# A change to a kernel

A Trainium2 kernel in raw Bass. Each change is traced through the code before it is run; then its result is given, and at the end why.

## The inputs

From the reference program:

~~~python
kernel_name = 'mk_gnn_preln_d1_gnn_r8_6d69e6'
~~~

The reference program's inputs, by name, type and shape:

~~~text
x: float32 [6250, 64]
src: int32 [200000]
dst: int32 [200000]
edge_attr_8: float32 [200000, 8]
L0_gnn_pp_W1: float32 [64, 64]
L0_gnn_pp_b1: float32 [64]
L0_gnn_pp_W2: float32 [64, 64]
L0_gnn_pp_b2: float32 [64]
L0_gnn_pi_W1: float32 [128, 64]
L0_gnn_pi_b1: float32 [64]
L0_gnn_pi_W2: float32 [64, 64]
L0_gnn_pi_b2: float32 [64]
L0_gnn_pi_W3: float32 [64, 512]
L0_gnn_ii_W1: float32 [64, 64]
L0_gnn_ii_b1: float32 [64]
L0_gnn_ii_W2: float32 [64, 64]
L0_gnn_ii_b2: float32 [64]
~~~

## The kernel

This version passes the check below. Parts that the changes do not touch are left out, as marked.

~~~python
from contextlib import ExitStack
import numpy as np
import concourse.bass as bass
from concourse import mybir
def program(nc, x, src, dst, edge_attr, pp_W1, pp_b1, pp_W2, pp_b2, pi_W1, pi_b1, pi_W2, pi_b2, pi_W3,
            ii_W1, ii_b1, ii_W2, ii_b2, out, u_tab, v_tab, loc_tab):
    f32, i32, u32, bf16 = mybir.dt.float32, mybir.dt.int32, mybir.dt.uint32, mybir.dt.bfloat16
    ALU, ACT, AX = mybir.AluOpType, mybir.ActivationFunctionType, mybir.AxisListType
    N, D = x.shape
    E, NB = edge_attr.shape
    P = 128
    EPS = 1e-5
    NPP = 50
    NP = N // NPP
    PAIRS = NPP // 2
    CHUNKS = [(q, min(4, PAIRS - q)) for q in range(0, PAIRS, 4)]
    NC = len(CHUNKS)
    HALF = 24
    X_CUTS = [0, 8, 24, 50]
    ON_ACT = (5, 6)
    SHARES = (slice(0, 112), slice(112, NP))
    TILES = 4
    GE = P * TILES
    FULL = E // GE
    PART = (E - FULL * GE) // TILES
    NG = FULL + 1
    RB = 4
    RQ = -(-NG // RB)
    W = P // 3
    BW = 512
    NBLK = -(-N // BW)
    F = NB * D
    FC = F // P
    NBT = TILES * NB
    QT = P // TILES
    UR = 8
    VR = 4
    HR = 4
    BR = 8
    BT = 4
    PIECE = 16
    PIECES = -(-FULL // PIECE)
    LD = 8
    UN = UR
    EARLY = N // 5 * 4
    EPP, LPP = EARLY // NP, (N - EARLY) // NP
    SLICE = 7
    BATCHES = -(-EPP // SLICE)
    LATE_G = NG - 33
    Y_STEP = LATE_G + 6
    LOOP_END = Y_STEP // UN * UN
    TURN = NG - 4
    assert EPP * NP == EARLY and LPP * NP == N - EARLY and LPP == 10 and Y_STEP + 4 * BATCHES < NG + 4
    assert NP * NPP == N and PART * TILES + FULL * GE == E and F == FC * P and NG <= PIECE * PIECES
    assert 3 * NB <= QT == 32 and UN % BR == 0 and 2 * D == P and RQ <= P
    ctx = ExitStack()
    with ctx:
        def sb(name, shape, dt=f32):
            return ctx.enter_context(nc.sbuf_tensor(name, shape, dt))
        def sem(name):
            return ctx.enter_context(nc.semaphore(name))
        def sems(name, n):
            return [sem(f"{name}{i}") for i in range(n)]
        x_sb = sb("x_sb", [NP, NPP * D])
        basis = sb("basis", [P, NG * NBT])
        src_e = sb("src_e", [P, NG * TILES], i32)
        loc_e = sb("loc_e", [P, NG * TILES])
        dst_e = loc_e[:, :].bitcast(i32)
        base_row = sb("base_row", [1, NG], i32)
        acc_all = sb("acc_all", [P, NBLK * BW])
        acc = acc_all[0:D + 1, :]
        ident = sb("ident", [P, P])
        ident_b = sb("ident_b", [P, P], bf16)
        iota_f = sb("iota_f", [P, BW])
        iota_i = sb("iota_i", [P, 2], i32)
        iota_p = sb("iota_p", [P, 3])
        iota_8 = sb("iota_8", [P, 1])
        spread = sb("spread", [P, NB, D], bf16)
        g_sb = sb("g_sb", [P, FC, D])
        w_out = sb("w_out", [D + 1, D])
        z_bias = sb("z_bias", [P, 1])
        s_bias = sb("s_bias", [P, 1])
        fast = sb("fast", [1, 1], i32)
        u_rows = sb("u_rows", [P, UR, TILES, D])
        v_win = sb("v_win", [3 * W, VR, D], bf16)
        loc_bc = sb("loc_bc", [P, VR, GE], bf16)
        hot_t = sb("hot_t", [3 * W, 2, GE], bf16)
        hot = sb("hot", [P, HR, TILES, W])
        st_sb = sb("st_sb", [P, 2, GE])
        b_parts = sb("b_parts", [P, 2 * PIECE, TILES, QT], bf16)
        b_rest = sb("b_rest", [P, PIECE, TILES, NB])
        bt_sb = sb("bt_sb", [P, BR, P], bf16)
        o_sb = sb("o_sb", [P, 2, FC, GE])
        tt_sb = sb("tt_sb", [P, 2, 2 * P])
        t_sb = sb("t_sb", [P, 2, TILES, D + 1])
        idx_u = sb("idx_u", [P, TILES], i32)
        idx_v = sb("idx_v", [P, TILES], i32)
        v_rows = sb("v_rows", [P, TILES, 3, D], bf16)
        s_sb = sb("s_sb", [P, TILES, D])
        dcur = sb("dcur", [P, TILES])
        dhot = sb("dhot", [P, TILES])
        hot_blk = o_sb[:, 1, :, :]
        w1 = sb("w1", [P, P])
        b1col = sb("b1col", [P, 1])
        p2 = sb("p2", [D, D])
        iw1 = sb("iw1", [D, D])
        wraw = sb("wraw", [D, 3, D])
        w3 = sb("w3", [D, D * NB])
        wt = sb("wt", [D, 3, D])
        a12 = sb("a12", [D, 2, D])
        w3t = sb("w3t", [D, F])
        b2col = sb("b2col", [D, 1])
        pb1col = sb("pb1col", [D, 1])
        b2row = sb("b2row", [1, D])
        uvw = sb("uvw", [P, 2, P])
        stats = sb("stats", [NP, 7, NPP])
        rowst = sb("rowst", [RQ, 5, RB])
        span1 = sb("span1", [1, 2])
        ones1 = sb("ones1", [1, P])
        zero1 = sb("zero1", [P, 1])
        dst_raw = sb("dst_raw", [RQ, RB, GE], i32)
        loc_rows = sb("loc_rows", [RQ, RB, TILES, P], bf16)
        a_t = acc_all[:, 0:PAIRS * NP]
        def v_part(c):
            start = PAIRS * NP + 12 * D * c if c < 4 else 12 * D * (c - 4)
            return acc_all[0:NP, start:start + 3 * D * CHUNKS[c][1]].bitcast(bf16).rearrange(
                "p (i w d) -> p i w d", w=3, d=D)
        h_t = st_sb[:, :, 0:4 * NP]
        u_out = basis[0:NP, 8 * PIECE * NBT:8 * PIECE * NBT + NPP * D].rearrange("p (i d) -> p i d", d=D)
        v_rest = loc_bc[0:NP].rearrange("p r e -> p (r e)").bitcast(f32).rearrange("p (r i d) -> p r i d", r=2, d=D)
        node_area = o_sb[0:NP, :, :, :].rearrange("p a c e -> p (a c e)")
        xn = node_area[:, 0:NPP * D].rearrange("p (i d) -> p i d", d=D)
        bn = node_area[:, NPP * D:NPP * (D + 6)].rearrange("p (i s) -> p i s", s=6)
        spread_ps = ctx.enter_context(nc.psum_tensor("spread_ps", [P, TILES, FC * P], f32))
        bank = [spread_ps[:, i, :] for i in range(TILES)] + [
            ctx.enter_context(nc.psum_tensor(f"bank{i}", [P, 512], f32))[:, :] for i in range(TILES, 8)]
        s_ps = [bank[4][:, 0:2 * P], bank[5][:, 0:2 * P]]
        z_ps, t_ps = bank[6][:, 0:2 * P], bank[6][:, 2 * P:2 * P + TILES * D]
        seg_ps = bank[7][0:D + 1, 0:W]
        y_area = bank[7][0:NP, D:D + SLICE * D]
        blk_ps = bank[7][0:D + 1, :]
        x_in = sems("x_in", len(X_CUTS) - 1)
        w1_in = sem("w1_in")
        w2_in = sem("w2_in")
        weights_in = sem("weights_in")
        padded = sem("padded")
        consts = sem("consts")
        rows_in = sem("rows_in")
        first = sem("first")
        var_made = sem("var_made")
        sq_done = sem("sq_done")
        scales = sem("scales")
        normed_v = sem("normed_v")
        normed_a = sem("normed_a")
        wprep_pe = sem("wprep_pe")
        wprep_act = sem("wprep_act")
        made = sem("made")
        ht_ps_ready = sem("ht_ps_ready")
        ht_ready = sem("ht_ready")
        a_ps_ready = sem("a_ps_ready")
        a_ready = sem("a_ready")
        u_ps_ready = sem("u_ps_ready")
        u_ready = sem("u_ready")
        u_stored = sem("u_stored")
        v_ps_ready = sem("v_ps_ready")
        v_first = sem("v_first")
        v_rested = sem("v_rested")
        v_second = sem("v_second")
        v_ready = sem("v_ready")
        v_stored = sem("v_stored")
        rows_done = sem("rows_done")
        loc_made = sem("loc_made")
        loc_stored = sem("loc_stored")
        starts_ps = sem("starts_ps")
        flag_ready = sem("flag_ready")
        base_read = sem("base_read")
        loc_ps = sem("loc_ps")
        acc_zero = sem("acc_zero")
        held = sem("held")
        ld = sems("ld", LD)
        last_in = sem("last_in")
        cols_in = sem("cols_in")
        u_in = sems("u_in", UR)
        v_in = sems("v_in", VR)
        loc_in = sems("loc_in", VR)
        part1 = sem("part1_")
        part1r = sem("part1r")
        part2 = sem("part2_")
        part3 = sem("part3_")
        loc_ready = sem("loc_ready")
        hot_t_ready = sem("hot_t_ready")
        hot_ready = sem("hot_ready")
        s_ready = sem("s_ready")
        st_ready = sem("st_ready")
        turned = sem("turned")
        spread_ready = sem("spread_ready")
        o_ready = sem("o_ready")
        z_ready = sem("z_ready")
        tt_ready = sem("tt_ready")
        t_ps_ready = sem("t_ps_ready")
        t_ready = sem("t_ready")
        seg_ready = sem("seg_ready")
        acc_done = sem("acc_done")
        g_idx = sem("g_idx")
        g_rows = sem("g_rows")
        g_s = sem("g_s")
        g_ps = sem("g_ps")
        g_turned = sem("g_turned")
        g_st = sem("g_st")
        g_spread = sem("g_spread")
        g_o = sem("g_o")
        g_z = sem("g_z")
        g_tt = sem("g_tt")
        g_tps = sem("g_tps")
        g_t = sem("g_t")
        g_hot = sem("g_hot")
        g_seg = sem("g_seg")
        acc_ready = sem("acc_ready")
        y_ps = sem("y_ps")
        y_ready = sem("y_ready")
        x_again = sem("x_again")
        stored = sem("stored")
        block = ctx.enter_context(nc.Block())
        def nodes_of(c):
            q0, n = CHUNKS[c]
            return slice(2 * q0, 2 * (q0 + n)), 2 * n
        def ld_count(k):
            return 32 * (k // LD + 1)
        N_WEIGHTS = 8
        STEPS = range(NG + 5)
        def slices_of(b):
            return range(SLICE * b, min(SLICE * b + SLICE, EPP))
        def has(g):
            return 0 <= g < NG
        def store_late(eng, b, some):
            cols = slice(b * LPP // 2 * D, (b + 1) * LPP // 2 * D)
            ol = out[EARLY:N, :].rearrange("(p i) d -> p (i d)", i=LPP)
            eng.dma_start(ol[some, cols], x_sb[some, EPP * D:][:, cols]).then_inc(stored, 16)
        @block.sync
        def _(sp):
# ... lines 241 to 250 left out
            def cut_of(k):
                return slice(k * PIECE, min((k + 1) * PIECE, FULL))
            def load_src(k):
                sp.dma_start(src_to[:, cut_of(k), :], ids(src)[:, cut_of(k), :]).then_inc(ld[k % LD], 16)
            def load_basis(k):
                sp.dma_start(bv[:, cut_of(k), :], edges[:, cut_of(k), :]).then_inc(ld[k % LD], 16)
            def load_last():
                sp.dma_start(src_e[0:PART, FULL * TILES:], rest(src)).then_inc(last_in, 16)
                sp.dma_start(basis[0:PART, FULL * NBT:], edge_attr[FULL * GE:E, :].rearrange(
                    "(p j) b -> p (j b)", j=TILES)).then_inc(last_in, 16)
            col = lambda v: v.rearrange("(p a) -> p a", a=1)
            row = lambda v: v.rearrange("(a d) -> a d", a=1)
            twice = lambda v: v.rearrange("(a p c) -> a p c", a=1, c=1).to_broadcast([2, D, 1])
            for dest, source in [
                (b2col[:], col(pp_b2)), (pb1col[:], col(pi_b1)), (b2row[:], row(pi_b2)), (w3[:], pi_W3),
# ... lines 266 to 304 left out
            def load_x():
                sides = [(0, EPP, x[0:EARLY, :]), (EPP, NPP, x[EARLY:N, :])]
                for lo, hi, of in sides:
                    for some in SHARES:
                        sp.dma_start(x_sb[some, lo * D:hi * D], of.rearrange("(p i) d -> p (i d)", i=hi - lo)[some, :]
                                     ).then_inc(x_again, 16)
            oe = out[0:EARLY, :].rearrange("(p i) d -> p (i d)", i=EPP)
            def store_early(lo, hi):
                cols = slice(lo * D, hi * D)
                for some in SHARES:
                    sp.dma_start(oe[some, cols], x_sb[some, cols]).then_inc(stored, 16)
            def store_rest():
                sp.wait_ge(y_ready, BATCHES)
                store_early(4 * SLICE, EPP)
                for b in range(2):
                    sp.wait_ge(y_ready, BATCHES + b + 1)
                    store_late(sp, b, SHARES[0])
                sp.wait_ge(stored, 128)
            with sp.If(is_fast):
                store_v()
                for n in range(NG):
                    if has(n):
                        g = n
                        k = g // PIECE + 2
                        if g % PIECE == 0 and k < PIECES:
                            if k >= LD:
                                sp.wait_ge(part1, k - LD + 1)
# ... lines 332 to 337 left out
                        if g == NG - 6:
                            sp.wait_ge(y_ready, 4)
                            store_early(0, 4 * SLICE)
                        start = sp.value_load(base_row[0:1, g:g + 1], min_val=0, max_val=N - W)
                        if g >= VR:
                            sp.wait_ge(hot_t_ready, g - VR + 1)
                        sp.dma_start(loc_bc[0:3 * W, g % VR, :], loc_tab[g:g + 1, :].to_broadcast(
                            [3 * W, GE])).then_inc(loc_in[g % VR], 16)
                        if g >= VR:
# ... lines 347 to 350 left out
            with sp.Else():
# ... lines 352 to 362 left out
                sp.wait_ge(y_ready, 4)
                store_early(0, 4 * SLICE)
                store_rest()
        @block.gpsimd
        def _(pool):
            nc.gpsimd.memset(w1[:], 0.0)
            nc.gpsimd.memset(dst_raw[:, RB - 1, :], N)
            pool.drain().then_inc(padded, 1)
            nc.gpsimd.memset(ident[:], 0.0)
            pool.drain()
            nc.gpsimd.affine_select(out=ident[:], in_=ident[:], compare_op=ALU.not_equal, fill=1.0, base=0,
                                    pattern=[[-1, P]], channel_multiplier=1)
# ... lines 375 to 377 left out
            nc.gpsimd.iota(iota_i[:, 0:1], pattern=[[0, 1]], base=0, channel_multiplier=1)
            pool.drain().then_inc(consts, 1)
            nc.gpsimd.iota(iota_f[:], pattern=[[1, BW]], base=0, channel_multiplier=0,
                           allow_small_or_imprecise_dtypes=True)
            nc.gpsimd.memset(b_parts[:], 0.0)
# ... lines 383 to 385 left out
            nc.gpsimd.memset(dst_e[:, FULL * TILES:], N)
            pool.drain().then_inc(consts, 1)
            pool.wait_ge(flag_ready, 1)
            is_fast = pool.value_load(fast[0:1, 0:1], min_val=0, max_val=1)
# ... lines 390 to 422 left out
        def _(act):
            twice = lambda v: v.rearrange("(a p c) -> a p c", a=1, c=1).to_broadcast([2, D, 1])
            for dest, source in [
                (wraw[:, 0, :], pp_W2), (wraw[:, 1:3, :], pi_W1.rearrange("(h k) d -> k h d", h=2)),
# ... lines 427 to 433 left out
            def root(h):
                i = (slice(0, HALF), slice(HALF, NPP))[h]
                act.wait_ge(var_made, h + 1)
                nc.scalar.activation(stats[:, 4, i], stats[:, 3, i], ACT.Sqrt).then_inc(sq_done, 1)
            def norm(c, h):
                act.wait_ge(scales, h + 1)
                i, n = nodes_of(c)
                for k in range(i.start, i.stop):
                    last = nc.scalar.activation(xn[:, k, :], x3[:, k, :], ACT.Identity, bias=stats[:, 6, k:k + 1],
                                                scale=stats[:, 5, k:k + 1])
                last.then_inc(normed_a, 1)
            def relu(c):
                n = CHUNKS[c][1] * NP
                act.wait_ge(ht_ps_ready, c + 1)
                if c >= 2:
                    act.wait_ge(a_ps_ready, c - 1)
                nc.scalar.activation(h_t[:, c % 2, 0:n], bank[c % 2][:, 0:n], ACT.Relu).then_inc(ht_ready, 1)
            def tanh(c):
                q0, n = CHUNKS[c]
                act.wait_ge(a_ps_ready, c + 1)
                nc.scalar.activation(a_t[:, q0 * NP:(q0 + n) * NP], bank[2 + c % 2][:, 0:n * NP], ACT.Tanh,
                                     bias=b1col[:, 0:1]).then_inc(a_ready, 1)
            act.wait_ge(consts, 1)
# ... lines 457 to 480 left out
            def v_one(c):
                n = 2 * CHUNKS[c][1]
                act.wait_ge(v_ps_ready, c + 1)
                nc.scalar.copy(v_part(c)[:, :, 0, :],
                               bank[c % 4][0:NP, 0:n * D].rearrange("p (i d) -> p i d", d=D)).then_inc(v_first, 1)
            def v_two(c):
                n = 2 * CHUNKS[c][1]
                act.wait_ge(v_rested, c + 1)
                nc.scalar.copy(v_part(c)[:, :, 1, :], v_rest[:, c % 2, 0:n, :]).then_inc(v_second, 1)
            def places(b):
                return nc.scalar.activation(loc_rows[:, b, :, :].rearrange("q a (j e) -> q a j e", j=TILES),
                                            dst_raw[:, b, :].rearrange("q (a e j) -> q a j e", a=TILES, j=TILES),
                                            ACT.Identity, bias=rowst[:, 4, b:b + 1])
            act.wait_ge(rows_done, 1)
            for c in range(NC + 1):
# ... lines 496 to 501 left out
                if c == RB - 1:
                    act.drain().then_inc(loc_made, 1)
                if c == 1:
                    act.wait_ge(wprep_pe, 4)
# ... lines 506 to 511 left out
            act.wait_ge(v_stored, 32 * NC)
            nc.scalar.copy(acc, zero1[0:D + 1, 0:1].to_broadcast([D + 1, NBLK * BW])).then_inc(acc_zero, 1)
            act.wait_ge(flag_ready, 1)
            is_fast = act.value_load(fast[0:1, 0:1], min_val=0, max_val=1)
            def tanh_z(r):
                return nc.scalar.activation(tt_sb[:, r, :], z_ps, ACT.Tanh, bias=z_bias[:, 0:1])
            def copy_t(r):
                return nc.scalar.copy(t_sb[:, r, :, 0:D].rearrange("p (h q) c -> p q h c", h=2),
                                      t_ps.rearrange("p (q h c) -> p q h c", q=2, h=2))
            def copy_st(r):
                tiles = st_sb[:, r, :].rearrange("p (a q j e) -> p j q a e", a=TILES, q=2, j=2)
                for j in range(2):
                    part = slice(j * D, (j + 1) * D)
                    for h in range(2):
                        last = nc.scalar.activation(tiles[h * D:(h + 1) * D, j], s_ps[r][part].rearrange(
                            "p (q a e) -> p q a e", q=2, a=TILES), ACT.Identity, bias=s_bias[part, 0:1])
                return last
            def make_s(n):
                act.wait_ge(s_ready, n + 1)
                if has(n - 2):
                    act.wait_ge(o_ready, n - 1)
                copy_st(n % 2).then_inc(st_ready, 1)
            def make_t(g):
                act.wait_ge(z_ready, g + 1)
                if g >= 2:
                    act.wait_ge(t_ps_ready, g - 1)
                tanh_z(g % 2).then_inc(tt_ready, 1)
                act.wait_ge(t_ps_ready, g + 1)
                if g >= 2:
                    act.wait_ge(seg_ready, g - 1)
                copy_t(g % 2).then_inc(t_ready, 1)
            def store_rest():
                for b in range(2):
                    act.wait_ge(y_ready, BATCHES + b + 1)
                    store_late(act, b, SHARES[1])
            with act.If(is_fast):
                for n in STEPS:
                    if has(n) and n < TURN:
                        make_s(n)
                    if has(n - 2):
                        make_t(n - 2)
                    if has(n) and n >= TURN:
                        make_s(n)
                store_rest()
            with act.Else():
                with act.Fori(0, NG) as g:
                    act.wait_ge(g_ps, g + 1)
                    copy_st(0)
                    act.drain().then_inc(g_st, 1)
                    act.wait_ge(g_z, g + 1)
                    tanh_z(0).then_inc(g_tt, 1)
# ... lines 563 to 566 left out
        def _(dve):
            x3 = x_sb[:, :].rearrange("p (i d) -> p i d", d=D)
            def bn_stats(i):
                for k in i:
                    last = nc.vector.bn_stats(bn[:, k, :], x3[:, k, :])
                return last
            def variance(h):
                i = (slice(0, HALF), slice(HALF, NPP))[h]
                dve.drain()
                nc.vector.tensor_tensor(stats[:, 0, i], bn[:, i, 1], bn[:, i, 4], ALU.add)
                nc.vector.tensor_tensor(stats[:, 1, i], bn[:, i, 1], bn[:, i, 4], ALU.subtract)
                nc.vector.tensor_tensor(stats[:, 2, i], bn[:, i, 2], bn[:, i, 5], ALU.add)
                dve.drain()
                nc.vector.scalar_tensor_tensor(out=stats[:, 1, i], in0=stats[:, 1, i], scalar=0.25,
                                               in1=stats[:, 1, i], op0=ALU.mult, op1=ALU.mult)
                nc.vector.tensor_scalar(stats[:, 2, i], stats[:, 2, i], 1.0 / D, EPS, ALU.mult, ALU.add)
                dve.drain()
                nc.vector.tensor_tensor(stats[:, 3, i], stats[:, 2, i], stats[:, 1, i], ALU.add).then_inc(var_made, 1)
                nc.vector.tensor_scalar(stats[:, 0, i], stats[:, 0, i], 0.5, None, ALU.mult)
            def scale(h):
                i = (slice(0, HALF), slice(HALF, NPP))[h]
                dve.wait_ge(sq_done, h + 1)
                nc.vector.reciprocal(stats[:, 5, i], stats[:, 4, i])
                dve.drain()
                nc.vector.scalar_tensor_tensor(out=stats[:, 6, i], in0=stats[:, 0, i], scalar=-1.0,
                                               in1=stats[:, 5, i], op0=ALU.mult, op1=ALU.mult).then_inc(scales, 1)
            def norm(c):
                i, n = nodes_of(c)
                wide = [NP, n, D]
                nc.vector.tensor_tensor(xn[:, i, :], x3[:, i, :], stats[:, 0, i].unsqueeze(2).to_broadcast(wide),
                                        ALU.subtract)
                dve.drain()
                nc.vector.tensor_tensor(xn[:, i, :], xn[:, i, :], stats[:, 5, i].unsqueeze(2).to_broadcast(wide),
                                        ALU.mult).then_inc(normed_v, 1)
            def u_copy(c):
                i, n = nodes_of(c)
                dve.wait_ge(u_ps_ready, c + 1)
                nc.vector.tensor_copy(u_out[:, i, :], bank[4 + c % 2][0:NP, 0:n * D].rearrange(
                    "p (i d) -> p i d", d=D)).then_inc(u_ready, 1)
            dve.wait_ge(x_in[0], 32)
# ... lines 607 to 624 left out
            nc.vector.tensor_scalar(iota_i[:, 1:2], iota_i[:, 0:1], NB - 1, None, ALU.bitwise_and)
            dve.drain()
            for k in (1, 2):
                nc.vector.tensor_scalar(iota_p[:, k:k + 1], iota_p[:, 0:1], float(k * W), float(W), ALU.is_ge,
                                        ALU.mult)
            nc.vector.tensor_copy(iota_8[:], iota_i[:, 1:2])
            dve.drain()
            nc.vector.tensor_tensor(iota_p[:, 1:2], iota_p[:, 1:2], iota_p[:, 2:3], ALU.add)
            u_copy(0)
            dve.wait_ge(rows_in, 48)
            nc.vector.tensor_reduce(out=rowst[:, 0, :], in_=dst_raw[:], axis=AX.X, op=ALU.min)
            dve.drain()
            nc.vector.tensor_scalar(rowst[:, 2, :], rowst[:, 0, :], float(N - W), None, ALU.min)
            u_copy(1)
            dve.drain()
            nc.vector.tensor_reduce(out=rowst[:, 1, :], in_=dst_raw[:], axis=AX.X, op=ALU.max)
            nc.vector.tensor_scalar(rowst[:, 4, :], rowst[:, 2, :], -1.0, None, ALU.mult)
            u_copy(2)
            dve.drain()
            nc.vector.tensor_reduce(
                out=rowst[FULL - (RB - 1) * RQ:FULL - (RB - 1) * RQ + 1, 1, RB - 1:RB],
                in_=dst_raw[FULL - (RB - 1) * RQ:FULL - (RB - 1) * RQ + 1, RB - 1, 0:E - FULL * GE],
                axis=AX.X, op=ALU.max)
            dve.drain()
            nc.vector.tensor_tensor(rowst[:, 3, :], rowst[:, 1, :], rowst[:, 2, :], ALU.subtract
                                    ).then_inc(rows_done, 1)
            nc.vector.tensor_tensor(iota_p[:, 0:1], iota_p[:, 0:1], iota_p[:, 1:2], ALU.subtract)
            u_copy(3)
            dve.wait_ge(consts, 2)
            nc.vector.tensor_scalar(spread[:], iota_f[:, 0:NB].unsqueeze(2).to_broadcast([P, NB, D]),
                                    iota_8[:, 0:1], None, ALU.is_equal).then_inc(made, 1)
            u_copy(4)
            u_copy(5)
# ... lines 658 to 660 left out
            nc.vector.tensor_reduce(out=span1[:, 1:2], in_=bank[2][0:1, LATE_G:NG], axis=AX.X, op=ALU.min)
            dve.drain()
            nc.vector.tensor_scalar(span1[:, 1:2], span1[:, 1:2], float(EARLY), float(W), ALU.is_lt, ALU.mult)
            dve.drain()
            nc.vector.tensor_tensor(span1[:, 0:1], span1[:, 0:1], span1[:, 1:2], ALU.max)
            dve.drain()
            nc.vector.tensor_scalar(fast[:], span1[:, 0:1], float(W), None, ALU.is_lt).then_inc(flag_ready, 1)
            nc.vector.tensor_copy(base_row[:], bank[2][0:1, 0:NG]).then_inc(base_read, 1)
            dve.wait_ge(flag_ready, 1)
            is_fast = dve.value_load(fast[0:1, 0:1], min_val=0, max_val=1)
            def v_less(c):
                n = 2 * CHUNKS[c][1]
                dve.wait_ge(v_first, c + 1)
                if c >= 2:
                    dve.wait_ge(v_ready, c - 1)
                nc.vector.tensor_tensor(v_rest[:, c % 2, 0:n, :], bank[c % 4][0:NP, 0:n * D].rearrange(
                    "p (i d) -> p i d", d=D), v_part(c)[:, :, 0, :], ALU.subtract).then_inc(v_rested, 1)
            def v_three(c):
                n = 2 * CHUNKS[c][1]
                dve.wait_ge(v_second, c + 1)
                nc.vector.tensor_tensor(v_part(c)[:, :, 2, :], v_rest[:, c % 2, 0:n, :], v_part(c)[:, :, 1, :],
                                        ALU.subtract).then_inc(v_ready, 1)
# ... lines 683 to 687 left out
            def products(r):
                return nc.vector.tensor_tensor(
                    o_sb[:, r, :, :].rearrange("p c (j e) -> p j c e", j=TILES),
                    st_sb[:, r, :].rearrange("p (j e) -> p j e", j=TILES).unsqueeze(2).to_broadcast(
                        [P, TILES, FC, P]),
                    spread_ps[:, :, :].rearrange("p j (c e) -> p j c e", c=FC), ALU.mult)
            def span_of(k):
                return min(PIECE, NG - k * PIECE)
            def parts_of(k):
                return b_parts[:, k % 2 * PIECE:k % 2 * PIECE + span_of(k), :, :]
            def rest_of(k):
                return b_rest[:, 0:span_of(k), :, :]
            def basis_of(k):
                return basis[:, k * PIECE * NBT:(k * PIECE + span_of(k)) * NBT].rearrange(
                    "p (g t b) -> p g t b", t=TILES, b=NB)
            def split_first(k):
                dve.wait_ge(ld[k % LD], ld_count(k))
                if k == PIECES - 1:
                    dve.wait_ge(last_in, 32)
                if k >= 2:
                    dve.wait_ge(turned, (k - 1) * (PIECE // BT))
                nc.vector.tensor_copy(parts_of(k)[:, :, :, 0:NB], basis_of(k)).then_inc(part1, 1)
            def split_less(k):
                dve.wait_ge(part1, k + 1)
                nc.vector.tensor_tensor(rest_of(k), basis_of(k), parts_of(k)[:, :, :, 0:NB], ALU.subtract
                                        ).then_inc(part1r, 1)
            def split_second(k):
                dve.wait_ge(part1r, k + 1)
                nc.vector.tensor_copy(parts_of(k)[:, :, :, NB:2 * NB], rest_of(k)).then_inc(part2, 1)
            def split_third(k):
                dve.wait_ge(part2, k + 1)
                nc.vector.tensor_tensor(parts_of(k)[:, :, :, 2 * NB:3 * NB], rest_of(k),
                                        parts_of(k)[:, :, :, NB:2 * NB], ALU.subtract).then_inc(part3, 1)
            def turn(m):
                g = m * BT
                dve.wait_ge(part3, g // PIECE + 1)
                if g >= BR:
                    dve.wait_ge(spread_ready, g - BR + BT)
                nc.vector.transpose(
                    bt_sb[:, g % BR:g % BR + BT, :].rearrange("p g e -> p (g e)"),
                    b_parts[:, g % (2 * PIECE):g % (2 * PIECE) + BT, :, :].rearrange("p g t q -> p (g t q)")
                ).then_inc(turned, 1)
            def places():
                dve.wait_ge(loc_ps, 1)
                for a in range(TILES):
                    last = nc.vector.tensor_copy(loc_e[:, :].rearrange("p (g a) -> p a g", a=TILES)[:, a],
                                                 bank[4 + a][:, 0:NG])
                last.then_inc(loc_ready, 1)
            def pick_t(g):
                dve.wait_ge(loc_in[g % VR], 16 * (g // VR + 1))
                if g >= 2:
                    dve.wait_ge(s_ready, g - 1)
                nc.vector.tensor_scalar(hot_t[:, g % 2, :], loc_bc[0:3 * W, g % VR, :], iota_p[0:3 * W, 0:1], None,
                                        ALU.is_equal).then_inc(hot_t_ready, 1)
            def add_early(b):
                cols = slice(slices_of(b).start * D, slices_of(b).stop * D)
                dve.wait_ge(y_ps, b + 1)
                nc.vector.tensor_tensor(x_sb[:, cols], x_sb[:, cols], y_area[:, 0:len(slices_of(b)) * D], ALU.add
                                        ).then_inc(y_ready, 1)
            def add_late():
                for b in range(2):
                    cols = slice((EPP + b * LPP // 2) * D, (EPP + (b + 1) * LPP // 2) * D)
                    dve.wait_ge(y_ps, BATCHES + b + 1)
                    nc.vector.tensor_tensor(x_sb[:, cols], x_sb[:, cols], bank[b][0:NP, 0:LPP // 2 * D], ALU.add
                                            ).then_inc(y_ready, 1)
            with dve.If(is_fast):
                split_first(0)
                split_less(0)
                split_second(0)
                split_third(0)
                turn(0)
                places()
                pick_t(0)
                for n in STEPS:
                    if n == 4:
                        dve.wait_ge(acc_zero, 1)
                    if has(n - 4):
                        g = n - 4
                        start = dve.value_load(base_row[0:1, g:g + 1], min_val=EARLY if g >= LATE_G else 0,
                                               max_val=N - W)
                        window = acc_all[0:D + 1, bass.ds(start, W)]
                        if g >= 1:
                            dve.wait_ge(acc_done, g)
                        dve.wait_ge(seg_ready, g + 1)
                        nc.vector.tensor_tensor(window, window, seg_ps, ALU.add).then_inc(acc_done, 1)
                    b = (n - Y_STEP) // 4 - 1
                    if n >= Y_STEP + 4 and n % 4 == Y_STEP % 4 and b < BATCHES:
                        dve.wait_ge(x_again, 64)
                        add_early(b)
                    k = n // PIECE + 1
                    if k < PIECES:
                        if n % PIECE == 6:
                            split_first(k)
                        if n % PIECE == 8:
                            split_less(k)
                        if n % PIECE == 10:
                            split_second(k)
                        if n % PIECE == 12:
                            split_third(k)
                    if n % BT == 2 and has(n + 2):
                        turn((n + 2) // BT)
                    if has(n + 1):
                        pick_t(n + 1)
                    if has(n - 2):
                        g = n - 2
                        if g == 0:
                            dve.wait_ge(loc_ready, 1)
                        if g >= HR:
                            dve.wait_ge(seg_ready, g - HR + 1)
                        nc.vector.tensor_tensor(
                            hot[:, g % HR, :, :],
                            loc_e[:, g * TILES:(g + 1) * TILES].unsqueeze(2).to_broadcast([P, TILES, W]),
                            iota_f[:, 0:W].unsqueeze(1).to_broadcast([P, TILES, W]),
                            ALU.is_equal).then_inc(hot_ready, 1)
                    if has(n - 1):
                        g = n - 1
                        dve.wait_ge(st_ready, g + 1)
                        if g >= 2:
                            dve.wait_ge(z_ready, g - 1)
                        dve.wait_ge(spread_ready, g + 1)
                        products(g % 2).then_inc(o_ready, 1)
                add_late()
            with dve.Else():
                for k in range(PIECES - LD, PIECES):
                    dve.wait_ge(ld[k % LD], ld_count(k))
                dve.wait_ge(last_in, 32)
                dve.wait_ge(cols_in, 16 * (PIECES + 1))
                dve.wait_ge(acc_zero, 1)
                dve.sem_inc(g_seg, 1)
                with dve.Fori(0, NG) as g:
                    nc.vector.tensor_copy(idx_u[:], src_e[:, bass.ds(g * TILES, TILES)])
                    nc.vector.tensor_copy(dcur[:], dst_e[:, bass.ds(g * TILES, TILES)])
                    for a in range(TILES):
                        for j in range(TILES):
                            nc.vector.tensor_copy(dhot[QT * j:QT * (j + 1), a:a + 1],
                                                  dst_e[QT * a:QT * (a + 1), bass.ds(g * TILES + j, 1)])
                    values = basis[:, bass.ds(g * NBT, NBT)].rearrange("p (t b) -> p t b", b=NB)
                    parts = b_parts[:, 0, :, :]
                    left = b_rest[:, 0, :, :]
                    nc.vector.tensor_copy(parts[:, :, 0:NB], values)
                    dve.drain()
                    nc.vector.tensor_scalar(idx_v[:], dcur[:], float(N - 1), None, ALU.min).then_inc(g_idx, 1)
                    nc.vector.tensor_tensor(left, values, parts[:, :, 0:NB], ALU.subtract)
                    dve.drain()
                    nc.vector.tensor_copy(parts[:, :, NB:2 * NB], left)
                    dve.drain()
                    nc.vector.tensor_tensor(parts[:, :, 2 * NB:3 * NB], left, parts[:, :, NB:2 * NB], ALU.subtract)
                    dve.drain()
                    nc.vector.transpose(bt_sb[:, 0, :], parts.rearrange("p t q -> p (t q)")).then_inc(g_turned, 1)
                    dve.wait_ge(g_rows, (g + 1) * (2 * TILES * 16))
                    nc.vector.tensor_tensor(s_sb[:], u_rows[:, 0], v_rows[:, :, 0, :], ALU.add)
                    for w in (2, 1):
                        dve.drain()
                        last = nc.vector.tensor_tensor(s_sb[:], s_sb[:], v_rows[:, :, w, :], ALU.add)
                    last.then_inc(g_s, 1)
                    dve.wait_ge(g_st, g + 1)
                    dve.wait_ge(g_spread, g + 1)
                    products(0).then_inc(g_o, 1)
                    dve.sem_inc(held, 1)
                    with dve.Fori(0, NBLK) as blk:
                        dve.wait_ge(g_seg, g * NBLK + blk + 1)
                        for j in range(TILES):
                            last = nc.vector.tensor_scalar(hot_blk[:, j, :], iota_f[:], dhot[:, j:j + 1], None,
                                                           ALU.is_equal)
                        last.then_inc(g_hot, 1)
                        dve.drain()
                        nc.vector.tensor_scalar(dhot[:], dhot[:], -float(BW), None, ALU.add)
                        dve.wait_ge(g_seg, g * NBLK + blk + 2)
                        block_sums = acc_all[0:D + 1, bass.ds(blk * BW, BW)]
                        nc.vector.tensor_tensor(block_sums, block_sums, blk_ps, ALU.add)
                        dve.drain()
                dve.drain().then_inc(acc_ready, 1)
                dve.wait_ge(x_again, 64)
                for b in range(BATCHES):
# ... lines 862 to 864 left out
        def _(pe):
            TWICE = (slice(0, D), slice(D, P))
            def transposes(c):
# ... lines 868 to 874 left out
                for q in range(n):
                    last = nc.tensor.transpose(
                        bank[c % 2][:, q * NP:(q + 1) * NP],
                        xn[:, 2 * (q0 + q):2 * (q0 + q) + 2, :].rearrange("p i d -> p (i d)"), ident[0:NP, 0:NP])
                last.then_inc(ht_ps_ready, 1)
            def layer1(c):
                n = CHUNKS[c][1] * NP
                pe.wait_ge(ht_ready, c + 1)
                if c >= 2:
                    pe.wait_ge(a_ready, c - 1)
                if c == 0:
                    pe.wait_ge(w1_in, 48)
                nc.tensor.matmul(bank[2 + c % 2][:, 0:n], w1[:], h_t[:, c % 2, 0:n], start=True,
                                 stop=True).then_inc(a_ps_ready, 1)
            def layer2(c, side, to):
                q0, n = CHUNKS[c]
                for q in range(n):
                    last = nc.tensor.matmul(
                        to[0:NP, q * 2 * D:(q + 1) * 2 * D].rearrange("p (i d) -> p i d", d=D),
                        a_t[:, (q0 + q) * NP:(q0 + q + 1) * NP], uvw[:, :, side * D:(side + 1) * D],
                        start=True, stop=True)
                return last
            def u_rows_of(c):
                pe.wait_ge(a_ready, c + 1)
                if c == 0:
                    pe.wait_ge(wprep_act, 3)
                if c >= 2:
                    pe.wait_ge(u_ready, c - 1)
                layer2(c, 0, bank[4 + c % 2]).then_inc(u_ps_ready, 1)
            def v_rows_of(c):
                if c >= 4:
                    pe.wait_ge(v_rested, c - 3)
                layer2(c, 1, bank[c % 4]).then_inc(v_ps_ready, 1)
            def warm(n):
                for _ in range(n):
                    nc.tensor.matmul(bank[7][:, 0:P], ident[:], ident[:], start=True, stop=True)
# ... lines 911 to 984 left out
            is_fast = pe.value_load(fast[0:1, 0:1], min_val=0, max_val=1)
            def has_group(n, u, lag, first, last_pass):
                if first:
                    return u >= lag
                return not last_pass or n + u - lag < NG
            def sum_v(u):
                for q in range(2):
                    for j in range(2):
                        tile = 2 * q + j
                        nc.tensor.matmul(
                            s_ps[u % 2][TWICE[j], q * P:(q + 1) * P].rearrange("k (a e) -> k a e", a=TILES),
                            v_win[:, u % VR, :],
                            hot_t[:, u % 2, :].rearrange("w (a t e) -> w t a e", a=TILES, t=TILES)[:, tile],
                            start=(q == 0), stop=False)
            def place_rows(rows, r, alone):
                for q in range(2):
                    last = nc.tensor.matmul(s_ps[r][:, q * P:(q + 1) * P],
                                            rows[:, 2 * q:2 * q + 2, :].rearrange("p j k -> p (j k)"), ident[:],
                                            start=alone and q == 0, stop=(q == 1))
                return last
            def spread_basis(r):
                for c in range(FC):
                    for a in range(TILES):
                        q = slice(QT * a, QT * a + 3 * NB)
                        last = nc.tensor.matmul(spread_ps[:, a, c * P:(c + 1) * P],
                                                spread[q, 2 * c:2 * c + 2, :].rearrange("p b k -> p (b k)"),
                                                bt_sb[q, r, :], start=True, stop=True)
                return last
            def z_group(r):
                for c in range(FC):
                    for h in range(2):
                        last = nc.tensor.matmul(z_ps[h * D:(h + 1) * D, 0:2 * P], g_sb[:, c, :],
                                                o_sb[:, r, c, 2 * h * P:(2 * h + 2) * P],
                                                start=(c == 0), stop=(c == FC - 1))
                return last
            def t_transposes(r):
                for q in range(2):
                    last = nc.tensor.transpose(t_ps[:, q * P:(q + 1) * P], tt_sb[:, r, q * P:(q + 1) * P], ident[:])
                return last
            early = acc[:, 0:EARLY].rearrange("c (p i) -> c i p", i=EPP)
            late = acc[:, EARLY:N].rearrange("c (p i) -> c i p", i=LPP)
            def y_slice(to, sums):
                for part in (slice(0, D), slice(D, NP)):
                    last = nc.tensor.matmul(to[part, :], sums[:, part], w_out[:], start=True, stop=True)
                return last
            def y_early(b, r):
                i = slices_of(b)
                for k in i[2 * r:2 * r + 2]:
                    last = y_slice(y_area[:, (k - i.start) * D:(k - i.start + 1) * D], early[:, k, :])
                    if k == i.stop - 1:
                        last.then_inc(y_ps, 1)
            def y_late():
                for b in range(2):
                    for i in range(LPP // 2):
                        last = y_slice(bank[b][0:NP, i * D:(i + 1) * D], late[:, b * LPP // 2 + i, :])
                    last.then_inc(y_ps, 1)
            def step(n, u, first, last_pass):
                def of(lag):
                    return has_group(n, u, lag, first, last_pass)
                def seen(lag, more=0):
                    return n + (u - lag + 1 + more)
                def newest():
                    pe.wait_ge(v_in[u % VR], n * (16 // VR) + 16 * (u // VR + 1))
                    pe.wait_ge(hot_t_ready, seen(0))
                    if of(2):
                        pe.wait_ge(st_ready, seen(2))
                    sum_v(u)
                    pe.wait_ge(u_in[u], n * (64 // UR) + 64)
                    place_rows(u_rows[:, u, :, :], u % 2, False).then_inc(s_ready, 1)
                turned_step = last_pass and n + u >= TURN
                if of(0) and not turned_step:
                    newest()
                if of(1):
                    if (u - 1) % BT == 0:
                        pe.wait_ge(turned, (n >> 2) + ((u - 1) // BT + 1))
                    if of(2):
                        pe.wait_ge(o_ready, seen(2))
                    spread_basis((u - 1) % BR).then_inc(spread_ready, 1)
                if of(2):
                    pe.wait_ge(o_ready, seen(2))
                    if of(3):
                        pe.wait_ge(t_ready, seen(3))
                    z_group(u % 2).then_inc(z_ready, 1)
                if of(3):
                    pe.wait_ge(t_ready, seen(3))
                    pe.wait_ge(hot_ready, seen(3))
                    if of(4):
                        pe.wait_ge(acc_done, seen(4))
                    if last_pass:
                        b, r = divmod(n + u - Y_STEP, 4)
                        if r == 0 and 1 <= b <= BATCHES:
                            pe.wait_ge(y_ready, b)
                        if 0 <= b < BATCHES:
                            y_early(b, r)
                    for j in range(TILES):
                        last = nc.tensor.matmul(seg_ps, t_sb[:, (u - 3) % 2, j, :], hot[:, (u - 3) % HR, j, :],
                                                start=(j == 0), stop=(j == TILES - 1))
                    last.then_inc(seg_ready, 1)
                if of(2):
                    pe.wait_ge(tt_ready, seen(2))
                    t_transposes(u % 2).then_inc(t_ps_ready, 1)
                if of(0) and turned_step:
                    newest()
            with pe.If(is_fast):
                pe.wait_ge(loc_ready, 1)
                for u in range(UN):
                    step(0, u, True, False)
                with pe.Fori(UN, LOOP_END, UN) as n:
                    for u in range(UN):
                        step(n, u, False, False)
                for n in range(LOOP_END, NG + 5, UN):
                    for u in range(UN):
                        step(n, u, False, True)
                pe.wait_ge(acc_done, NG)
                y_late()
            with pe.Else():
                with pe.Fori(0, NG) as g:
                    pe.wait_ge(g_s, g + 1)
                    place_rows(s_sb, 0, True).then_inc(g_ps, 1)
                    pe.wait_ge(g_turned, g + 1)
                    spread_basis(0).then_inc(g_spread, 1)
                    pe.wait_ge(g_o, g + 1)
                    z_group(0).then_inc(g_z, 1)
                    pe.wait_ge(g_tt, g + 1)
                    t_transposes(0).then_inc(g_tps, 1)
                    pe.wait_ge(g_t, g + 1)
                    pe.sem_inc(held, 1)
                    with pe.Fori(0, NBLK) as blk:
                        pe.wait_ge(g_hot, g * NBLK + blk + 1)
                        for j in range(TILES):
                            last = nc.tensor.matmul(blk_ps, t_sb[:, 0, j, :], hot_blk[:, j, :],
                                                    start=(j == 0), stop=(j == TILES - 1))
# ... lines 1117 to 1124 left out
NAMES = ["x", "src", "dst", "edge_attr_8"] + ["L0_gnn_" + n for n in (
    "pp_W1", "pp_b1", "pp_W2", "pp_b2", "pi_W1", "pi_b1", "pi_W2", "pi_b2", "pi_W3", "ii_W1", "ii_b1", "ii_W2",
    "ii_b2")]
def kernel(**inputs):
# ... lines 1129 to 1132 left out
    aps = [nc.dram_tensor(n, arrays[n].shape, mybir.dt.from_np(arrays[n].dtype), kind="ExternalInput").ap()
# ... lines 1134 to 1136 left out
    out = nc.dram_tensor("out", (n_nodes, d), f32, kind="ExternalOutput").ap()
    u_tab = nc.dram_tensor("u_tab", (n_nodes, d), f32).ap()
    v_tab = nc.dram_tensor("v_tab", (n_nodes, 3, d), mybir.dt.bfloat16).ap()
    loc_tab = nc.dram_tensor("loc_tab", (392, 512), mybir.dt.bfloat16).ap()
# ... lines 1141 to 1144 left out
~~~

## The check

Each version is built for the chip and then run in the instruction-level simulator with its race detector on. The run must end, and the outputs must be finite and agree with the reference within bounds. A version can fail by a data race, a semaphore race, a deadlock, NaN or inf, wrong values, a read of memory that it has not written, or a refusal by the build. The simulator fills memory that was never written with NaN and refuses most reads of bytes that still belong to an earlier tile. The race detector takes semaphore waits and drains, with what follows from them, as order. Queue order serves between TensorE's matmuls and transposes, except in the row-tile case below; on another engine it does not order a compute instruction's write after an earlier compute instruction's read, whatever the distance. It also counts as data races, when nothing orders them, two engines on one PSUM bank and 32-partition quadrant, reads included; two matmuls from different row tiles of one tiling mode into one bank and quadrant; and two Pool instructions in which different Q7 cores both read or both write the same 16 partitions, the cores being counted from each operand's start partition. A wait on an engine's compute instruction covers its earlier compute instructions. Most reads of SBUF or PSUM bytes last written under another tensor's name are refused, padding included.

## Change 1, to the kernel above

~~~diff
--- before.py
+++ after.py
@@ -139,6 +139,8 @@
         seg_ps = bank[7][0:D + 1, 0:W]
         y_area = bank[7][0:NP, D:D + SLICE * D]
         blk_ps = bank[7][0:D + 1, :]
+        iota_ps = bank[5][:, 2 * P:2 * P + W]
+        pick_ps = bank[5][0:3 * W, 2 * P + 64:2 * P + 65]
         x_in = sems("x_in", len(X_CUTS) - 1)
         w1_in = sem("w1_in")
         w2_in = sem("w2_in")
@@ -188,6 +190,7 @@
         part2 = sem("part2_")
         part3 = sem("part3_")
         loc_ready = sem("loc_ready")
+        iota_ready = sem("iota_ready")
         hot_t_ready = sem("hot_t_ready")
         hot_ready = sem("hot_ready")
         s_ready = sem("s_ready")
@@ -733,6 +736,9 @@
                     last = nc.vector.tensor_copy(loc_e[:, :].rearrange("p (g a) -> p a g", a=TILES)[:, a],
                                                  bank[4 + a][:, 0:NG])
                 last.then_inc(loc_ready, 1)
+            def iotas():
+                dve.wait_ge(loc_ready, 1)
+                nc.vector.tensor_copy(iota_ps, iota_f[:, 0:W]).then_inc(iota_ready, 1)
             def pick_t(g):
                 dve.wait_ge(loc_in[g % VR], 16 * (g // VR + 1))
                 if g >= 2:
@@ -757,6 +763,7 @@
                 split_third(0)
                 turn(0)
                 places()
+                iotas()
                 pick_t(0)
                 for n in STEPS:
                     if n == 4:
@@ -791,13 +798,13 @@
                     if has(n - 2):
                         g = n - 2
                         if g == 0:
-                            dve.wait_ge(loc_ready, 1)
+                            dve.wait_ge(iota_ready, 1)
                         if g >= HR:
                             dve.wait_ge(seg_ready, g - HR + 1)
                         nc.vector.tensor_tensor(
                             hot[:, g % HR, :, :],
                             loc_e[:, g * TILES:(g + 1) * TILES].unsqueeze(2).to_broadcast([P, TILES, W]),
-                            iota_f[:, 0:W].unsqueeze(1).to_broadcast([P, TILES, W]),
+                            iota_ps.unsqueeze(1).to_broadcast([P, TILES, W]),
                             ALU.is_equal).then_inc(hot_ready, 1)
                     if has(n - 1):
                         g = n - 1
~~~

### Trace

1. Hunks in order.
 - Names: `iota_ps = bank[5][:, 2 * P:2 * P + W]`, bank 5, columns 256..297, 128 partitions; `pick_ps`, bank 5, column 320, partitions 0..125.
 - Semaphore `iota_ready`.
 - New `iotas()`: a VectorE copy SBUF to bank 5 after `loc_ready`.
 - Call of `iotas()` between `places()` and `pick_t(0)`.
 - In the step loop, `hot` waits on `iota_ready` at g = 0, and its second input moves from `iota_f` to `iota_ps`.

2. `pick_ps` has no reader or writer in the printed lines. `iota_ps` ends at byte 298*4 = 1192 of a 2048-byte bank, so it is in bounds. It is fp32, written by VectorE, which is a legal 4-byte PSUM write.

3. Is the new `hot` operand legal? The inputs are `loc_e` (SBUF) and `iota_ps` (PSUM). The Trainium skill's PSUM page allows at most one tensor input from PSUM on a VectorE instruction, and here there is exactly one. The stride-0 broadcast stays in the free dimensions. Legal.

4. Can the iota copy meet leftovers in bank 5? `places()` reads `bank[4 + a][:, 0:NG]`, bank 5 at a = 1, and `iotas()` waits `loc_ready` >= 1, which its last copy raises. TensorE produced those columns before `loc_ps` 1, on which `places()` waits. So the write follows them.

5. Can the copy collide with the first `s_ps[1]` write? On TensorE, group 0 uses `s_ps[0]`, bank 4. Group 1 uses bank 5 and waits `pe.wait_ge(hot_t_ready, seen(0))`, value 2. `pick_t(1)` raises that and is issued after `iotas()`; a wait on an engine's compute instruction covers its earlier compute ones. Ordered.

6. Do later matmuls destroy the iota data? `sum_v` starts with `start=(q == 0)` into columns 0..255. By the skill's PSUM page, that clears has_written bits over the bank and leaves data not written. `place_rows` writes columns 0..255 as well. Columns 256..297 keep the iota, so the values would stay right.

7. Is the read at DVE step n ordered against other engines on bank 5? First trip, n = 2, g = 0. The DVE order in that step is: `turn(1)`, `pick_t(3)`, `hot(0)`, then `dve.wait_ge(st_ready, g + 1)` for products of group 1, value 2.
 - `pick_t(3)` waits `s_ready` >= 2, so the group 1 matmuls into bank 5 are finished.
 - The same `s_ready` = 2 releases ACT: `make_s(1)` waits `s_ready` >= 2 and `copy_st(1)` reads `s_ps[1]`, bank 5, from all four quadrants.
 - The last `st_ready` value DVE has waited for is 1, at step 1. The wait for 2 stands after `hot(0)`.
 - In the other direction, ACT's `make_s(1)` waits nothing that `hot(0)` raises; `has(n - 2)` is false at n = 1.
 The ScalarE read and the VectorE read therefore have no order, on the same bank and quadrants. The skill's PSUM page counts reads against reads as a collision, and the check does too.

8. TensorE side, group 3, bank 5: it waits `hot_t_ready` >= 4, raised by `pick_t(3)`, which precedes `hot(0)`, and `st_ready` >= 2 from ACT. Nothing before it in TensorE's steps 0..2 waits on `hot_ready`: the first such wait, `seen(3)` = 1, sits in step 3 under `of(3)`, after `newest()`. So the group 3 matmuls are also unordered with `hot(0)`.

9. Middle trip, n = 101, g = 99: `pick_t(102)` needs `s_ready` >= 101. TensorE group 101 (odd, bank 5) needs `hot_t_ready` >= 102, given by `pick_t(101)` at DVE step 100. It can stream while `hot(99)` reads bank 5. The same pattern repeats through the run. In the tail the newest group moves to the end of TensorE's step once n >= TURN, which does not mend the earlier trips.

10. Deadlock check: `iota_ready` is raised once, before the wait on 1, on the same engine in order. No cycle is added. `hot_ready` counts are unchanged. `iota_ready` has a single increment, so there is no semaphore race.

11. These accesses lie in the `is_fast` branch. The inputs that set `fast` are not shown; the `Else` branch never reads `iota_ps`. Parts of the kernel left out (lines 911 to 984) hold setup matmuls before the branch and do not order step 2.

12. Weighing: operands, data survival and semaphores hold. The fault is placing a table read at every step in the bank that `s_ps[1]` uses. It is first met at `hot(0)` against `copy_st(1)`, and soon against the group 3 matmuls, with no ordering wait on either side. Forecast: the race detector reports a PSUM bank conflict on bank 5.

Verdict before the run: it fails with a data race (chance of passing: 3 in 100).

### Result

The version failed with a data race.

~~~text
PsumBankConflict: PSUM bank conflict (core 0): DVE READ(bank5) and the earlier Activation READ(bank5) both use PSUM bank 5, partitions 0-31, and nothing orders them: the earlier instruction is Activation instruction #65 and engine DVE is only synchronized with Activation instructions through #63.
Prior Instruction I-12291 : ACT Activation out=[dt.float32@st_sb_set+66048:[[1024, 64], [64, 2], [128, 4], [1, 32]]] in=[dt.float32@bank5_set:[[512, 64], [1, 256]], dt.float32@s_bias_set:[[1, 64], [1, 1]], 1, 0] func=ActivationFunctionType.Identity 
Current Instruction I-17223 : DVE TensorTensor wait:S[iota_ready]>=1 out=[dt.float32@hot_set:[[672, 128], [1, 168]]] in=[dt.float32@loc_e_set:[[1564, 128], [1, 4], [0, 42]], dt.float32@bank5_set+256:[[512, 128], [0, 4], [1, 42]]] op=AluOpType.is_equal  update:S[hot_ready]++1
~~~

## Trying a fix

Step 7 found it: Activation #65 is a bank 5 read of `copy_st(1)`, DVE is `hot(0)` with `iota_ready`, and synchronization through #63 lacks `st_ready` 2. A repair must keep every `iota_ps` read between an odd group's `st_ready` and the next odd `pick_t`, also curing steps 8 and 9.

~~~diff
--- before.py
+++ after.py
@@ -794,17 +794,21 @@
                     if n % BT == 2 and has(n + 2):
                         turn((n + 2) // BT)
+                    if n % 2 == 0:
+                        if has(n - 1):
+                            dve.wait_ge(st_ready, n)
+                        for g in (n - 2, n - 1):
+                            if not has(g):
+                                continue
+                            if g == 0:
+                                dve.wait_ge(iota_ready, 1)
+                            if g >= HR:
+                                dve.wait_ge(seg_ready, g - HR + 1)
+                            nc.vector.tensor_tensor(
+                                hot[:, g % HR, :, :],
+                                loc_e[:, g * TILES:(g + 1) * TILES].unsqueeze(2).to_broadcast([P, TILES, W]),
+                                iota_ps.unsqueeze(1).to_broadcast([P, TILES, W]),
+                                ALU.is_equal).then_inc(hot_ready, 1)
                     if has(n + 1):
                         pick_t(n + 1)
-                    if has(n - 2):
-                        g = n - 2
-                        if g == 0:
-                            dve.wait_ge(iota_ready, 1)
-                        if g >= HR:
-                            dve.wait_ge(seg_ready, g - HR + 1)
-                        nc.vector.tensor_tensor(
-                            hot[:, g % HR, :, :],
-                            loc_e[:, g * TILES:(g + 1) * TILES].unsqueeze(2).to_broadcast([P, TILES, W]),
-                            iota_ps.unsqueeze(1).to_broadcast([P, TILES, W]),
-                            ALU.is_equal).then_inc(hot_ready, 1)
                     if has(n - 1):
                         g = n - 1
~~~

At even n, `st_ready` n closes odd group n - 1; both reads then precede `pick_t(n + 1)`, whose `hot_t_ready` gates the next bank 5 matmuls. The guard at n = -1 guards n = 0, and group 390 alone is built at n = 392. The new risk is a deadlock, but group n - 1 needs only `hot` up to n - 4, and four slots suffice. Survival of columns 256..297 in the simulator is the remaining doubt. Chance of passing: 88 in 100.

The patched version passed the check.

The run confirms that the patched order is free of races and deadlock and that the table's columns survive in the simulator; the patched version was not run on a chip. It cures the fault. It gives up the overlap of even-step `pick_t(n + 1)` with group n - 1's `copy_st`.

"A repair must keep every `iota_ps` read" there: false as a must, since a read may also come after the next odd `pick_t` if TensorE waits on `hot_ready` for it before that odd group's matmuls; against `copy_st` of the odd group before, a read in bank 5 still needs an order, which following that group's `st_ready` gives here, as would ACT waiting on `hot_ready` for the read before that `copy_st`. "The guard at n = -1 guards n = 0": false as written, there is no step n = -1; at n = 0 `has(n - 1)` is false, so nothing is waited for.

## Why change 1 failed

The deciding rule goes by bank and quadrant, reads included; it stands in the check and on the PSUM page. Before the change `hot` took its iota operand from `iota_f` in SBUF, so no VectorE instruction of the fast step loop touched bank 5, and TensorE and ACT were ordered there by `s_ready` and `st_ready`.

A chip would be harmed whenever the accesses overlap: the page measures ScalarE-read with VectorE-read as `PSUM_COLLISION`, with wrong data. Not run there.

The trace in hindsight. The forecast was right, by the true cause. Step 7 decided it.

Steps 7, 8 and 9 hold, and the counts recompute: 298*4 = 1192, `s_ready` >= 2 at n = 2, `hot_t_ready` >= 4 and `st_ready` >= 2 for group 3, and `s_ready` >= 101 at n = 101.

Step 4 (who wrote bank 5 before `loc_ps`) and step 11 ("hold setup matmuls") rested on left-out lines. The result settles that the fast branch ran. The second conflict, in steps 8 and 9, TensorE's odd groups against `hot`, was not reported by the first run. The patched version orders it too: both reads of an even step come before `pick_t(n + 1)`, for whose `hot_t_ready` the next odd group waits.

To carry over. When a constant operand is moved into unused columns of a PSUM bank, list every access by another engine to that bank in the same 32-partition quadrants, reads included, and find for each the order that puts it before or after each new access; disjoint columns give no protection.
